# A change to a kernel

A Trainium2 kernel in raw Bass. Each change is traced through the code before it is run; then its result is given, and at the end why.

## The inputs

From the reference program:

~~~python
kernel_name = 'mk_conv_attn_hybrid_d2_conv_nhwc128_r4_942bb1'
~~~

The reference program's inputs, by name, type and shape:

~~~text
x: float32 [16, 56, 56, 32]
L0_conv_norm1_g: float32 [32]
L0_conv_norm1_b: float32 [32]
L0_conv_qkv_w: float32 [96, 32]
L0_conv_qkv_b: float32 [96]
L0_conv_out_w: float32 [32, 32]
L0_conv_out_b: float32 [32]
L0_conv_pe_table: float32 [4, 169]
L0_conv_norm2_g: float32 [32]
L0_conv_norm2_b: float32 [32]
L0_conv_mlp_w1: float32 [128, 32]
L0_conv_mlp_b1: float32 [128]
L0_conv_mlp_w2: float32 [32, 128]
L0_conv_mlp_b2: float32 [32]
L1_attn_Wq: float32 [32, 32]
L1_attn_bq: float32 [32]
L1_attn_Wk: float32 [32, 32]
L1_attn_bk: float32 [32]
L1_attn_Wv: float32 [32, 32]
L1_attn_bv: float32 [32]
L1_ffn_gate_w: float32 [16, 32]
L1_ffn_gate_b: float32 [16]
L1_ffn_weight1: float32 [16, 33, 128]
L1_ffn_weight2: float32 [16, 129, 32]
~~~

## The kernel

This version passes the check below. Parts that the changes do not touch are left out, as marked.

~~~python
from contextlib import ExitStack
import numpy as np
import concourse.bass as bass
from concourse import mybir
F32 = mybir.dt.float32
F16 = mybir.dt.float16
BF16 = mybir.dt.bfloat16
ALU = mybir.AluOpType
ACT = mybir.ActivationFunctionType
AX_X = mybir.AxisListType.X
B, H, W, C = 16, 56, 56, 32
S = H * W
WS, SHIFT, NH = 7, 3, 4
HD = C // NH
HIDDEN = 4 * C
L = WS * WS
GB = 4
G = B // GB
NC = H // WS
CT = WS * W
NU = W // WS // 2
# ... lines 22 to 26 left out
TL = S - (NT - 1) * T
KN = 448
NK = S // KN
QC = 4 * T
NQ = -(-S // QC)
# ... lines 32 to 37 left out
VS_GN = VS_BV + 2 + 2 * G
# ... lines 39 to 45 stand in the diff
NCONST = _at
def shape_constants():
    p = np.arange(128)
    c = np.zeros((128, NCONST), np.float32)
    def put(name, value):
        at, w = CONST[name]
        c[:, at:at + w] = value
    same = (p[:, None] // C == p[None, :] // C).astype(np.float32)
    put("ident", np.eye(128))
# ... lines 55 to 62 stand in the diff
    put("lo_q", -(p[:, None] // C == 1).astype(np.float32))
    put("lo_k", -(p[:, None] // C == 2).astype(np.float32))
# ... lines 65 to 67 left out
def conv_attention_moe(nc, a, cst_d, out):
    ctx = ExitStack()
    with ctx:
        ctx.enter_context(nc.allow_non_contiguous_dma("small weights, token rows"))
        def sb(name, shape, dt=F32):
            return ctx.enter_context(nc.sbuf_tensor(name, shape, dt))
        def sem(name):
            return ctx.enter_context(nc.semaphore(name))
# ... lines 76 to 84 stand in the diff
        wsmall = sb("wsmall", [128, 5, GB, C])
        w1raw = sb("w1raw", [128, GB, C])
# ... lines 87 to 92 stand in the diff
        wqr = sb("wqr", [96, 3, C])
        wkr = sb("wkr", [96, 3, C])
        wva = sb("wva", [96, 65])
        gateb = sb("gateb", [128, 1])
        relb = sb("relb", [128, NH, L])
        relr = sb("relr", [128, NH, L])
        gn = sb("gn", [128, G, 4])
# ... lines 100 to 108 left out
        def carve(n, parts=128):
            v = arena[0:parts, at[0]:at[0] + n]
            at[0] += n
            assert at[0] <= ARENA
            return v
        xin = carve(GB * SP * C, PI).rearrange("p (b n c) -> p b n c", b=GB, c=C)
        xin2 = carve(2 * GB * SP * C, PI).rearrange("p (i n b c) -> p i n b c", i=2, b=GB, c=C)
# ... lines 116 to 124 stand in the diff
        ex = carve(2 * GB * NH * L).rearrange("p (i n) -> p i n", i=2)
        pr = carve(2 * GB * NH * 64).rearrange("p (i n) -> p i n", i=2)
        mx = carve(4 * GB * NH).rearrange("p (i n) -> p i n", i=4)
# ... lines 128 to 134 stand in the diff
        rt = carve(CT)
# ... lines 136 to 168 left out
        ps = ctx.enter_context(nc.psum_tensor("ps", [128, 8, 512], F32))
        def cv(name, parts=128, at_=0):
            o, w = CONST[name]
            return cst[at_:at_ + parts, o:o + w]
        G1, B1N, QB, KB, VB, OB, G2, B2N, M2B, M1B = range(10)
        BK, BV, BO, B1, BKH, BQM, SQM = 0, 1, 2, 3, 4, 8, 12
        s_cst = sem("constants_loaded")
        s_w = sem("weights_loaded")
        s_bias = sem("relative_bias_loaded")
        s_clear = sem("cleared")
        s_vec = sem("setup_vector_steps")
        s_wt = sem("weights_transposed")
        s_wb = sem("bias_products")
        s_xin = sem("input_loaded")
        s_xt = sem("input_transposed")
        s_xorder = sem("input_ordered")
        s_xe = sem("input_evacuated")
        s_gsd = sem("groupnorm_std")
# ... lines 187 to 195 stand in the diff
        moe = {n: sem("moe_" + n) for n in (
# ... lines 197 to 202 stand in the diff
            return v.rearrange("(n o) -> n o", o=1)
        def image(g, row, rows):
            return ximg[:, bass.ds(g * HALO + row, rows), :]
# ... lines 206 to 250 left out
        def _(sp):
# ... lines 252 to 317 left out
            for h in range(B // PB):
                sp.wait_ge(moe["add"], NT * (h + 1))
                for k in range(PB * h, PB * (h + 1)):
                    b = (k - 1) % B
                    sp.dma_start(out_d[b, 0:(NT - 1) * T, :].rearrange("(t p) c -> p t c", p=T), tok[:, k, 0:NT - 1, :])\
                      .then_inc(moe["stored"], 16)
                    sp.dma_start(out_d[b, (NT - 1) * T:S, :], tok[0:TL, k, NT - 1, :]).then_inc(moe["stored"], 16)
            sp.wait_ge(moe["stored"], 32 * B)
        @block.gpsimd
        def _(pool):
# ... lines 328 to 331 left out
            pool.memset(half[:, :], -0.5).then_inc(s_clear, 1)
# ... lines 333 to 355 stand in the diff
                k, rows = len(chunk_tiles(c)), tile_rows(4 * c)
                i = (NQ * p + c) % 2
                pool.wait_ge(att["o"], b * NQ + c + 1)
                pool.tensor_tensor(oa[0:rows, i, 0:k, :], oa[0:rows, i, 0:k, :], ob[0:rows, i, 0:k, :], ALU.add)\
                    .then_inc(att["sum"], 1)
                pool.wait_ge(att["sum"], b * NQ + c + 1)
# ... lines 362 to 364 left out
            def normalize_slot(b):
                k = 0 if isinstance(b, int) and b == B else b
                pool.wait_ge(att["ln"], b * 5 + 5)
                pool.tensor_tensor(lnv[:, 4, :], lnv[:, 3, :], half[:, :], ALU.pow).then_inc(s_pow, 1)
                pool.wait_ge(s_pow, b + 1)
                pool.tensor_tensor(xf[:, :, bass.ds(k, 1), :].rearrange("p t o c -> p (t o) c"), lnc[:, :, :],
                                   lnv[:, 4, :].rearrange("p (t o) -> p t o", o=1).broadcast_to([128, NT, C]),
                                   ALU.mult).then_inc(att["xf"], 1)
# ... lines 373 to 397 left out
        def _(act):
# ... lines 399 to 407 left out
            for g in range(G):
                act.wait_ge(s_xin, 16 * (g + 1))
                if g >= 2:
                    act.wait_ge(s_xt, NK * (g - 1))
# ... lines 412 to 467 stand in the diff
                    act.wait_ge(att["prod"], b * (2 * NK) + n + 1)
                    act.activation(hi[0:96, n % 2, :], ps[0:96, bank, 0:KN], ACT.Copy).then_inc(att["hi"], 1)
                elif kind == "value":
                    p = par(b)
                    act.wait_ge(att["vprod"], b * NV + n + 1)
                    k = min(7, NT - 7 * n)
                    if n == NV - 1:
                        k -= 1
                        src = ps[0:TL, bank, 65 * k:65 * (k + 1)]
                        act.activation(vh[p][0:TL, NT - 1, 0:C + 1], src[:, 0:C + 1], ACT.Copy)
                        act.activation(res[p][0:TL, NT - 1, :], src[:, C + 1:65], ACT.Copy)
                    src = ps[:, bank, 0:65 * k].rearrange("p (t n) -> p t n", n=65)
                    act.activation(vh[p][:, 7 * n:7 * n + k, 0:C + 1], src[:, :, 0:C + 1], ACT.Copy)
                    act.activation(res[p][:, 7 * n:7 * n + k, :], src[:, :, C + 1:65], ACT.Copy).then_inc(att["vcopy"], 1)
# ... lines 482 to 535 left out
        def _(dve):
            steps = [0]
            def step(ins, wait=True):
                steps[0] += 1
                ins.then_inc(s_vec, 1)
                if wait:
                    dve.wait_ge(s_vec, steps[0])
            def bcast(v, n):
                return v.rearrange("p (o c) -> p o c", o=1).broadcast_to([v.shape[0], n, v.shape[1]])
# ... lines 545 to 559 left out
            for i in range(3):
                dve.tensor_tensor(wbd[:, i, :].rearrange("p (j c) -> p j c", j=GB), bcast(wrep[:, i, :], GB), mask("blk4", C),
                                  ALU.mult)
# ... lines 563 to 578 stand in the diff
            dve.wait_ge(s_wb, 1)
            dve.tensor_scalar(bv[:, 16:17], ps[:, 4, 0:1], pv[:, QB:QB + 1], float(HD) ** -0.5, ALU.add, ALU.mult)
            dve.tensor_scalar(bv[:, SQM:SQM + GB], cv("blk4"), float(HD) ** -0.5, None, ALU.mult)
            dve.tensor_scalar(bv[:, BK:BK + 1], ps[:, 4, 1:2], pv[:, KB:KB + 1], None, ALU.add)
            dve.tensor_scalar(bv[:, B1:B1 + 1], ps[:, 5, 0:1], pv[:, M1B:M1B + 1], None, ALU.add)
            step(dve.tensor_scalar(bv[:, BV:BV + 1], ps[:, 4, 2:3], pv[:, VB:VB + 1], None, ALU.add))
            assert steps[0] == VS_BV
# ... lines 586 to 592 stand in the diff
                img = ximg[:, g * HALO:(g + 1) * HALO, :].rearrange("p r c -> p (r c)")
# ... lines 594 to 602 left out
                step(dve.bn_aggr(gn[:, g, 0:2], bns[:, :, :].rearrange("p c s -> p (c s)")))
            assert steps[0] == VS_GN
# ... lines 605 to 676 stand in the diff
            dve.memset(xr[32:33, :], 1.0)
# ... lines 678 to 681 left out
            def consume(b, p, kind, n, j, done):
                bank = 4 + j % 2
                if kind == "proj":
                    dst, m = (q2[p], "lo_q") if n < NK else (k2[p], "lo_k")
                    cols = slice(KN * (n % NK), KN * (n % NK) + KN)
                    dve.wait_ge(att["hi"], b * (2 * NK) + n + 1)
                    dve.scalar_tensor_tensor(dst[0:96, cols], hi[0:96, n % 2, :], cv(m, 96), ps[0:96, bank, 0:KN],
                                             ALU.mult, ALU.add).then_inc(att["ring"], 1)
                elif kind == "value":
                    dve.wait_ge(att["vcopy"], b * NV + n + 1)
# ... lines 692 to 699 left out
                else:
# ... lines 701 to 706 left out
                    if m == NK - 1:
                        dve.wait_ge(att["ring"], done)
                        at_ = 4 * ((NQ * p + c) % 2) + i
# ... lines 710 to 737 left out
                dve.tensor_reduce(lnv[:, 0, :], tb, AX_X, ALU.add).then_inc(att["ln"], 1)
                dve.wait_ge(att["ln"], b * 5 + 1)
                dve.tensor_scalar(lnv[:, 1, :], lnv[:, 0, :], 1.0 / C, None, ALU.mult).then_inc(att["ln"], 1)
# ... lines 741 to 745 left out
                dve.tensor_tensor(lnq[:, :, :], lnc[:, :, :], lnc[:, :, :], ALU.mult).then_inc(att["ln"], 1)
# ... lines 747 to 749 left out
                dve.tensor_scalar(lnv[:, 3, :], lnv[:, 2, :], 1.0 / C, 1e-5, ALU.mult, ALU.add).then_inc(att["ln"], 1)
# ... lines 751 to 778 left out
            for h in range(B // PB):
# ... lines 780 to 811 left out
                for t in range(NT):
# ... lines 813 to 815 left out
                    dve.tensor_tensor(v, v, ps[0:rows, 3 + t % 4, 0:PB * C].rearrange("p (b c) -> p b c", b=PB), ALU.add)\
                       .then_inc(moe["add"], 1)
        @block.tensor
        def _(pe):
            def ident(n):
# ... lines 821 to 827 left out
            pe.transpose(ps[:, 6, 0:C], w2raw[:, :], ident(C)).then_inc(s_wt, 1)
            pe.wait_ge(s_vec, VS_FOLD)
            for i in range(3):
# ... lines 831 to 837 stand in the diff
                for n in range(NK):
                    if g:
                        pe.wait_ge(s_xe, NK * (g - 1) + n + 1)
                    for j in range(4):
                        k = 4 * n + j
                        last = pe.transpose(ps[:, n, PI * j:PI * (j + 1)], xin2[:, g % 2, k].rearrange("p b c -> p (b c)"), ident(PI))
# ... lines 844 to 924 stand in the diff
                    pe.wait_ge(att["ring"], done)
# ... lines 926 to 931 left out
                elif kind == "value":
# ... lines 933 to 936 left out
                    last.then_inc(att["vprod"], 1)
# ... lines 938 to 942 left out
            def max_row(b, p, c):
# ... lines 944 to 946 left out
                for t in chunk_tiles(c):
                    rows, i = tile_rows(t), t % 4
                    at_ = 4 * ((NQ * p + c) % 2) + i
# ... lines 950 to 952 left out
            def second_pass(b, p, x):
                c, tiles, _ = steps2[x]
# ... lines 955 to 964 left out
            def values(b, p, x):
                c, tiles, _ = steps2[x]
                if rests_v[x]:
                    pe.wait_ge(att["rest_v"], b * rests_v[-1] + rests_v[x])
                if rests_p[x]:
                    pe.wait_ge(att["rest_p"], b * rests_p[-1] + rests_p[x])
                if x == first_of[c] and c:
                    pe.wait_ge(att["o"], b * NQ + c)
                for t, at_ in tiles:
                    for q in chunk_tiles(c):
                        rows, i = tile_rows(q), q % 4
                        o = ps[0:rows, 6, 65 * i:65 * i + 65]
                        cols = slice(at_ + T * i, at_ + T * i + rows)
                        pe.matmul(o, pk[:, x % DEPTH, cols].bitcast(BF16)[:, 1::2], vh[p][:, t, 0:65],
                                  start=(t == 0 and i == 0), stop=False, skip_group_check=True)
                        last = pe.matmul(o[:, 0:33], pl[:, x % DEPTH, cols], vh[p][:, t, 0:33], start=False,
                                         stop=(t == NT - 1), skip_group_check=True)
                last.then_inc(att["av"], 1)
# ... lines 983 to 1086 left out
~~~

## The check

Each version is built for the chip and then run in the instruction-level simulator with its race detector on. The run must end, and the outputs must be finite and agree with the reference within bounds. A version can fail by a data race, a semaphore race, a deadlock, NaN or inf, wrong values, a read of memory that it has not written, or a refusal by the build. The simulator fills memory that was never written with NaN and refuses most reads of bytes that still belong to an earlier tile.

## Change 1, to the kernel above

~~~diff
--- before.py
+++ after.py
@@ -39,7 +39,7 @@
 VS_STAGE0 = VS_GN + 2
 CONST = {}
 _at = 0
-for _n, _w in (("ident", 128), ("negident", 128), ("center", 128), ("mean", 128), ("vmask", 128), ("blk4", GB),
+for _n, _w in (("ident", 128), ("negident", 128), ("center", 128), ("mean", 128), ("vhead", 2 * C), ("blk4", GB),
                ("head4", NH), ("blk8", PB), ("lo_q", 1), ("lo_k", 1), ("one", 8), ("eps", 1)):
     CONST[_n] = (_at, _w)
     _at += _w
@@ -55,8 +55,8 @@
     put("negident", -np.eye(128))
     put("mean", same / C)
     put("center", np.eye(128) - same / C)
-    h, pair, ch = np.meshgrid(np.arange(2), np.arange(2), np.arange(C), indexing="ij")
-    put("vmask", ((ch // HD) == 2 * pair + h).reshape(1, 128))
+    pair, ch = np.meshgrid(np.arange(2), np.arange(C), indexing="ij")
+    put("vhead", (ch // HD).reshape(1, -1) == 2 * pair.reshape(1, -1) + p[:, None] // 64)
     put("blk4", p[:, None] // C == np.arange(GB)[None, :])
     put("head4", (p[:, None] % C) // HD == np.arange(NH)[None, :])
     put("blk8", p[:, None] // E == np.arange(PB)[None, :])
@@ -76,9 +76,7 @@
         xa_d = nc.dram_tensor("xa_scratch", (B * C, S), F32, kind="Internal").ap()
         res_d = nc.dram_tensor("res_scratch", (B * C, S), F32, kind="Internal").ap()
         cst = sb("cst", [128, NCONST])
-        wp = sb("wp", [128, 3 * 128])
-        wvm = sb("wvm", [128, 4, C])
-        wv = sb("wv", [128, 2, GB, 64])
+        wp = sb("wp", [128, 4 * 128])
         w1t = sb("w1t", [128, HIDDEN])
         w1f = sb("w1f", [128, GB, HIDDEN])
         w2t = sb("w2t", [128, C])
@@ -87,6 +85,7 @@
         w2raw = sb("w2raw", [C, HIDDEN])
         wrep = sb("wrep", [128, 5, C])
         wbd = sb("wbd", [128, 3, 128])
+        wsum = sb("wsum", [128, GB])
         wgate = sb("wgate", [128, GB, E])
         pv = sb("pv", [128, 16])
         bv = sb("bv", [128, 17])
@@ -116,9 +115,10 @@
         at[0] = 0
         xg = carve(CT)
         sq = carve(CT)
-        sd = carve(CT)
-        rs = carve(CT)
-        xn = carve(CT)
+        sd = carve(3 * CT).rearrange("p (k n) -> p k n", k=3)
+        rs = carve(3 * CT).rearrange("p (k n) -> p k n", k=3)
+        xn = carve(2 * CT).rearrange("p (i n) -> p i n", i=2)
+        xn2 = carve(CT)
         qz = carve(GB * CT).rearrange("p (j n) -> p j n", j=GB)
         kz = carve(NH * CT).rearrange("p (h n) -> p h n", h=NH)
         sc = carve(2 * GB * NH * L).rearrange("p (i n) -> p i n", i=2)
@@ -128,7 +128,6 @@
         pt = carve(2 * 8 * 113).rearrange("p (i n) -> p i n", i=2)
         vs = carve(2 * GB * 128).rearrange("p (i n) -> p i n", i=2)
         oc = carve(CT)
-        o2 = carve(CT)
         gh = carve(GB * CT).rearrange("p (j n) -> p j n", j=GB)
         t1 = carve(CT)
         xa = carve(CT)
@@ -187,9 +186,9 @@
         s_clear2 = sem("attention_cleared")
         s_pow = sem("pow_steps")
         conv = {n: sem("conv_" + n) for n in (
-            "xg", "center", "square", "var", "std", "rstd", "norm", "qk", "kz", "score", "vprod", "bias", "max", "sub",
-            "exp", "sum", "rsum", "prob", "ptrans", "pcopy_a", "pcopy_b", "vcopy", "av", "oc", "oproj", "o2", "hid",
-            "gelu", "y", "t1", "rt", "stored")}
+            "xg", "qz", "kz", "score", "vprod", "bias", "max", "sub", "exp", "sum", "rsum", "prob", "ptrans", "pcopy_a",
+            "pcopy_b", "vcopy", "av", "oc", "hid", "gelu", "y", "t1", "rt", "stored")}
+        ln = [{n: sem(f"norm{k + 1}_{n}") for n in ("center", "square", "var", "std", "rstd", "norm")} for k in range(3)]
         att = {n: sem("attn_" + n) for n in (
             "load", "prod", "hi", "vprod", "vcopy", "score1", "mxp", "maxall", "mrow", "mcopy", "score2", "exp",
             "av", "rden", "o", "tok", "ln", "ss", "xf", "ring", "rest_v", "rest_p", "sum")}
@@ -197,6 +196,7 @@
             "xft", "xftc_v", "xftc_a", "logit", "logitc", "top", "exp", "mk", "mt", "mtc_v", "mtc_a", "pool", "poolc",
             "hid", "gelu", "out", "outc", "outt", "bdo", "scat", "add", "weights", "stored")}
         block = ctx.enter_context(nc.Block())
+        VB_, PT_, XB, YB, ZB = 2, 3, 5, 6, 7
         x_d = a["x"].rearrange("b h w c -> b (h w) c")
         out_d = out.rearrange("b h w c -> b (h w) c")
         def col(v):
@@ -333,23 +333,45 @@
             pool.memset(tok[:, 0, :, :], 0.0).then_inc(s_clear, 1)
             pool.memset(tok[:, 1:B, NT - 1, :], 0.0).then_inc(s_clear, 1)
             pool.wait_ge(s_clear, 5)
-            with pool.Fori(0, G * NC) as it:
-                for u in range(NU + 1):
-                    if u < NU:
-                        i = u % 2
-                        pool.wait_ge(conv["max"], it * NU + u + 1)
-                        s3 = sc[0:113, i, :].rearrange("p (m k) -> p m k", k=L)
-                        pool.tensor_tensor(s3, s3, mx[0:113, i, :].rearrange("p (m o) -> p m o", o=1)
-                                           .broadcast_to([113, GB * NH, L]), ALU.subtract).then_inc(conv["sub"], 1)
-                    if u >= 1:
-                        i = (u - 1) % 2
-                        pool.wait_ge(conv["rsum"], it * NU + u)
-                        if u >= 3:
-                            pool.wait_ge(conv["ptrans"], it * (2 * NU) + 2 * (u - 2))
-                        pool.tensor_tensor(pr[0:113, i, :].rearrange("p (m k) -> p m k", k=64)[:, :, 0:L],
-                                           ex[0:113, i, :].rearrange("p (m k) -> p m k", k=L),
-                                           mx[0:113, 2 + i, :].rearrange("p (m o) -> p m o", o=1)
-                                           .broadcast_to([113, GB * NH, L]), ALU.mult).then_inc(conv["prob"], 1)
+            def subtract(v, u):
+                i = u % 2
+                pool.wait_ge(conv["max"], v + 1)
+                s3 = sc[0:113, i, :].rearrange("p (m k) -> p m k", k=L)
+                pool.tensor_tensor(s3, s3, mx[0:113, i, :].rearrange("p (m o) -> p m o", o=1)
+                                   .broadcast_to([113, GB * NH, L]), ALU.subtract).then_inc(conv["sub"], 1)
+            def probabilities(v, u):
+                i = u % 2
+                pool.wait_ge(conv["rsum"], v + 1)
+                pool.tensor_tensor(pr[0:113, i, :].rearrange("p (m k) -> p m k", k=64)[:, :, 0:L],
+                                   ex[0:113, i, :].rearrange("p (m k) -> p m k", k=L),
+                                   mx[0:113, 2 + i, :].rearrange("p (m o) -> p m o", o=1)
+                                   .broadcast_to([113, GB * NH, L]), ALU.mult).then_inc(conv["prob"], 1)
+            def residual(n):
+                pool.wait_ge(ln[2]["norm"], n + 1)
+                if not (isinstance(n, int) and n == 0):
+                    pool.wait_ge(conv["stored"], n * 32)
+                pool.tensor_tensor(rt[:, :], t1[:, :], xa[:, :], ALU.add).then_inc(conv["rt"], 1)
+            def chunk(it, post=True, pre=True):
+                for u in range(NU):
+                    v = it * NU + u
+                    if u + 1 < NU or pre:
+                        probabilities(v + 1, u + 1)
+                    if u == 0 and post:
+                        residual(it - 2)
+                    if u + 2 < NU or pre:
+                        subtract(v + 2, u + 2)
+            subtract(0, 0)
+            probabilities(0, 0)
+            subtract(1, 1)
+            chunk(0, post=False)
+            chunk(1, post=False)
+            with pool.Fori(0, G * NC // 2 - 2) as i:
+                chunk(i * 2 + 2)
+                chunk(i * 2 + 3)
+            chunk(G * NC - 2)
+            chunk(G * NC - 1, pre=False)
+            residual(G * NC - 2)
+            residual(G * NC - 1)
             def slot(b):
                 return 0 if isinstance(b, int) and b == B - 1 else b + 1
             def tokens(b, p, c):
@@ -412,56 +434,100 @@
                 act.activation(xin2[:, g % 2], xin.rearrange("p b n c -> p n b c"), ACT.Copy).then_inc(s_xorder, 1)
             act.wait_ge(s_vec, VS_GN)
             act.activation(gn[:, :, 2], gn[:, :, 1], ACT.Sqrt, bias=cv("eps")[:, 0:1]).then_inc(s_gsd, 1)
-            def layer_norm(it, k):
-                act.wait_ge(conv["center"], it * 3 + k)
-                act.activation(sq[:, :], ps[:, 7, 0:CT], ACT.Square).then_inc(conv["square"], 1)
-                act.wait_ge(conv["var"], it * 3 + k)
-                act.activation(sd[:, :], ps[:, 5, 0:CT], ACT.Sqrt, bias=cv("eps")[:, 0:1]).then_inc(conv["std"], 1)
-            def values_and_exp(it, u):
-                i = u % 2
-                act.wait_ge(conv["vprod"], it * NU + u + 1)
-                if u >= 2:
-                    act.wait_ge(conv["av"], it * NU + u - 1)
-                act.activation(vs[0:113, i, :], ps[0:113, 7, :], ACT.Copy)\
-                   .then_inc(conv["vcopy"], 1)
-                act.wait_ge(conv["sub"], it * NU + u + 1)
-                if u >= 2:
-                    act.wait_ge(conv["prob"], it * NU + u - 1)
-                act.activation(ex[0:113, i, :], sc[0:113, i, :], ACT.Exp).then_inc(conv["exp"], 1)
-            def probs_a(it, u):
-                i = u % 2
-                act.wait_ge(conv["ptrans"], it * (2 * NU) + 2 * u + 1)
-                if u >= 2:
-                    act.wait_ge(conv["av"], it * NU + u - 1)
-                act.activation(pt[:, i, 0:4 * 113].rearrange("p (n q) -> p n q", q=113),
-                               ps[:, 4, :].rearrange("p (n q) -> p n q", q=128)[:, :, 0:113], ACT.Copy)\
+            def square(n, k, bank, bias=None):
+                act.wait_ge(ln[k]["center"], n + 1)
+                if bias is None:
+                    act.activation(sq[:, :], ps[:, bank, 0:CT], ACT.Square).then_inc(ln[k]["square"], 1)
+                else:
+                    act.activation(sq[:, :], ps[:, bank, 0:CT], ACT.Square, bias=bias).then_inc(ln[k]["square"], 1)
+            def root(n, k):
+                act.wait_ge(ln[k]["var"], n + 1)
+                act.activation(sd[:, k, :], ps[:, ZB, 0:CT], ACT.Sqrt, bias=cv("eps")[:, 0:1]).then_inc(ln[k]["std"], 1)
+            def exponentials(v, u):
+                act.wait_ge(conv["sub"], v + 1)
+                act.activation(ex[0:113, u % 2, :], sc[0:113, u % 2, :], ACT.Exp).then_inc(conv["exp"], 1)
+            def probs_a(v, u):
+                act.wait_ge(conv["ptrans"], 2 * v + 1)
+                act.activation(pt[:, u % 2, 0:4 * 113].rearrange("p (n q) -> p n q", q=113),
+                               ps[:, PT_, :].rearrange("p (n q) -> p n q", q=128)[:, :, 0:113], ACT.Copy)\
                    .then_inc(conv["pcopy_a"], 1)
-            with act.Fori(0, G * NC) as it:
-                layer_norm(it, 1)
-                act.wait_ge(conv["qk"], it * 2 + 1)
+            def weighted_copy(v, u):
+                act.wait_ge(conv["av"], v + 1)
+                at_ = 4 * C * 2 + 2 * L * (u % 2)
+                act.activation(oc[:, :].rearrange("p (r w c) -> p w r c", r=WS, c=WS)[:, 2 * u:2 * u + 2],
+                               ps[:, VB_, at_:at_ + 2 * L].rearrange("p (w r c) -> p w r c", r=WS, c=WS), ACT.Copy)\
+                   .then_inc(conv["oc"], 1)
+            def queries(n):
+                act.wait_ge(conv["qz"], n * 2 + 1)
                 for j in range(GB):
-                    act.activation(qz[:, j, :], ps[:, 4, 0:CT], ACT.Identity, bias=bv[:, BQM + j:BQM + j + 1],
+                    act.activation(qz[:, j, :], ps[:, YB, 0:CT], ACT.Identity, bias=bv[:, BQM + j:BQM + j + 1],
                                    scale=bv[:, SQM + j:SQM + j + 1])
-                act.wait_ge(conv["qk"], it * 2 + 2)
+            def keys(n):
+                act.wait_ge(conv["qz"], n * 2 + 2)
                 for h in range(NH):
-                    last = act.activation(kz[:, h, :], ps[:, 5, 0:CT], ACT.Identity, bias=bv[:, BKH + h:BKH + h + 1],
+                    last = act.activation(kz[:, h, :], ps[:, ZB, 0:CT], ACT.Identity, bias=bv[:, BKH + h:BKH + h + 1],
                                           scale=cv("head4")[:, h:h + 1])
                 last.then_inc(conv["kz"], 1)
-                values_and_exp(it, 0)
-                for u in range(1, NU):
-                    values_and_exp(it, u)
-                    probs_a(it, u - 1)
-                probs_a(it, NU - 1)
-                act.wait_ge(conv["av"], it * NU + NU)
-                act.activation(oc[:, :].rearrange("p (r w c) -> p w r c", r=WS, c=WS),
-                               ps[:, 6, 0:CT].rearrange("p (w r c) -> p w r c", r=WS, c=WS), ACT.Copy)\
-                   .then_inc(conv["oc"], 1)
-                act.wait_ge(conv["oproj"], it + 1)
-                act.activation(o2[:, :], ps[:, 4, 0:CT], ACT.Identity, bias=bv[:, BO:BO + 1]).then_inc(conv["o2"], 1)
-                layer_norm(it, 2)
-                act.wait_ge(conv["hid"], it + 1)
-                act.activation(gh[:, :, :], ps[:, 0:GB, 0:CT], ACT.Gelu, bias=bv[:, B1:B1 + 1]).then_inc(conv["gelu"], 1)
-                layer_norm(it, 3)
+            def gelu(n, j):
+                act.wait_ge(conv["hid"], n * GB + j + 1)
+                act.activation(gh[:, j, :], ps[:, (XB, XB, XB, YB)[j], 0:CT], ACT.Gelu, bias=bv[:, B1:B1 + 1])\
+                   .then_inc(conv["gelu"], 1)
+            def chunk(it, post=True, pre=True):
+                v, n = it * NU, it - 1
+                if post:
+                    weighted_copy(v - 1, NU - 1)
+                    square(n, 1, XB, bv[:, BO:BO + 1])
+                probs_a(v, 0)
+                exponentials(v + 1, 1)
+                if post:
+                    root(n, 1)
+                if pre:
+                    square(it + 1, 0, YB)
+                weighted_copy(v, 0)
+                if pre:
+                    root(it + 1, 0)
+                probs_a(v + 1, 1)
+                exponentials(v + 2, 2)
+                if post:
+                    gelu(n, 0)
+                weighted_copy(v + 1, 1)
+                if post:
+                    gelu(n, 1)
+                if pre:
+                    queries(it + 1)
+                probs_a(v + 2, 2)
+                if pre:
+                    keys(it + 1)
+                exponentials(v + 3, 3)
+                weighted_copy(v + 2, 2)
+                if post:
+                    gelu(n, 2)
+                    gelu(n, 3)
+                    square(n, 2, YB)
+                probs_a(v + 3, 3)
+                if pre:
+                    exponentials(v + 4, 0)
+                if post:
+                    root(n, 2)
+            square(0, 0, YB)
+            root(0, 0)
+            queries(0)
+            keys(0)
+            exponentials(0, 0)
+            chunk(0, post=False)
+            chunk(1)
+            with act.Fori(0, G * NC // 2 - 2) as i:
+                chunk(i * 2 + 2)
+                chunk(i * 2 + 3)
+            chunk(G * NC - 2)
+            chunk(G * NC - 1, pre=False)
+            weighted_copy(G * NC * NU - 1, NU - 1)
+            square(G * NC - 1, 1, XB, bv[:, BO:BO + 1])
+            root(G * NC - 1, 1)
+            for j in range(GB):
+                gelu(G * NC - 1, j)
+            square(G * NC - 1, 2, YB)
+            root(G * NC - 1, 2)
             def split_or_copy(b, kind, n, j):
                 bank = 4 + j % 2
                 if kind == "proj":
@@ -563,16 +629,15 @@
             dve.tensor_tensor(wp[:, 256:384].rearrange("p (j c) -> p j c", j=GB), bcast(wrep[:, 3, :], GB), mask("blk4", C),
                               ALU.mult)
             dve.tensor_tensor(wgate[:, :, :], bcast(wrep[:, 4, 0:E], GB), mask("blk4", E), ALU.mult)
-            dve.scalar_tensor_tensor(wvm[:, :, :],
-                                     cv("vmask").rearrange("p (n c) -> p n c", c=C), pv[:, G1:G1 + 1],
-                                     bcast(wrep[:, 2, :], 4), ALU.mult, ALU.mult)
             for j in range(GB):
                 dve.tensor_scalar(w1f[:, j, :], w1t[:, :], pv[:, G2:G2 + 1], cv("blk4")[:, j:j + 1], ALU.mult, ALU.mult)
             step(dve.tensor_copy(wva[64:96, C + 1:65], cv("ident", 32, 64)[:, 64:96]))
-            for j in range(GB):
-                dve.tensor_scalar(wv[:, :, j, :], wvm[:, :, :].rearrange("p (h a) c -> p h (a c)", h=2),
-                                  cv("blk4")[:, j:j + 1], None, ALU.mult)
+            wo = wp[:, 256:384].rearrange("p (j c) -> p j c", j=GB)
+            dve.tensor_reduce(wsum[:, :], wo, AX_X, ALU.add)
             step(dve.memset(wva[C:C + 1, C:C + 1], 1.0))
+            dve.scalar_tensor_tensor(wo, wsum[:, :].rearrange("p (j o) -> p j o", o=1).broadcast_to([128, GB, C]),
+                                     -1.0 / C, wo, ALU.mult, ALU.add)
+            dve.tensor_scalar(wp[:, 384:512], wbd[:, 2, :], pv[:, G1:G1 + 1], None, ALU.mult)
             step(dve.tensor_scalar(wp[:, 0:256], wbd[:, 0:2, :].rearrange("p i c -> p (i c)"), pv[:, G1:G1 + 1], None,
                                    ALU.mult))
             assert steps[0] == VS_FOLD
@@ -586,7 +651,7 @@
             dve.tensor_scalar(bv[:, BQM:BQM + GB], cv("blk4"), bv[:, 16:17], None, ALU.mult)
             dve.tensor_scalar(bv[:, BKH:BKH + NH], cv("head4"), bv[:, BK:BK + 1], None, ALU.mult)
             dve.wait_ge(s_wb, 2)
-            step(dve.tensor_scalar(bv[:, BO:BO + 1], ps[:, 4, 3:4], pv[:, OB:OB + 1], None, ALU.add))
+            step(dve.tensor_copy(bv[:, BO:BO + 1], ps[:, 4, 3:4]))
             dve.wait_ge(s_bias, 16 * 2 * L)
             step(dve.tensor_copy(relb[:, :, :], relr[:, :, ::-1]))
             for g in range(G):
@@ -605,72 +670,123 @@
             dve.wait_ge(s_gsd, 1)
             step(dve.reciprocal(gn[:, :, 3], gn[:, :, 2]))
             dve.memset(pr[:, :, :], 0.0)
-            dve.memset(ps[:, 7, :], 0.0)
-            step(dve.memset(ps[:, 0:4, :], 0.0))
+            step(dve.memset(ps[:, 0:VB_ + 1, :], 0.0))
             assert steps[0] == VS_STAGE0
-            def bias_and_max(it, u):
+            def place(n):
+                return n // NC, n % NC
+            def group_norm(n):
+                g, c = place(n)
+                mean = gn[:, bass.ds(g, 1), 0]
+                rstd = gn[:, bass.ds(g, 1), 3]
+                xg3 = xg[:, :].rearrange("p (r c) -> p r c", c=W)
+                src = image(g, c * WS, WS)
+                dve.tensor_scalar(xg3[:, :, SHIFT:W], src[:, :, 0:W - SHIFT], mean, rstd, ALU.subtract, ALU.mult)
+                dve.tensor_scalar(xg3[:, :, 0:SHIFT], src[:, :, W - SHIFT:W], mean, rstd, ALU.subtract, ALU.mult)\
+                   .then_inc(conv["xg"], 1)
+            def bias_and_max(v, u):
                 i = u % 2
-                dve.wait_ge(conv["score"], it * NU + u + 1)
-                if u >= 2:
-                    dve.wait_ge(conv["exp"], it * NU + u - 1)
-                s4 = sc[0:113, i, :].rearrange("p (j n) -> p j n", j=GB)
-                dve.tensor_tensor(s4, ps[0:113, 0:GB, 0:NH * L],
-                                  bcast(relb[0:113, :, :].rearrange("p h k -> p (h k)"), GB), ALU.add)\
-                   .then_inc(conv["bias"], 1)
-                dve.wait_ge(conv["bias"], it * NU + u + 1)
+                dve.wait_ge(conv["score"], v + 1)
+                dve.tensor_tensor(sc[0:113, i, :].rearrange("p (b j n) -> p b j n", b=2, j=2),
+                                  ps[0:113, 0:2, 0:2 * NH * L].rearrange("p b (j n) -> p b j n", j=2),
+                                  relb[0:113, :, :].rearrange("p (b j h) k -> p b j (h k)", b=1, j=1)
+                                  .broadcast_to([113, 2, 2, NH * L]), ALU.add).then_inc(conv["bias"], 1)
+                dve.wait_ge(conv["bias"], v + 1)
                 dve.tensor_reduce(mx[0:113, i, :], sc[0:113, i, :].rearrange("p (m k) -> p m k", k=L), AX_X, ALU.max)\
                    .then_inc(conv["max"], 1)
-            def sums(it, u):
+            def sums(v, u):
                 i = u % 2
-                dve.wait_ge(conv["exp"], it * NU + u + 1)
+                dve.wait_ge(conv["exp"], v + 1)
                 dve.tensor_reduce(mx[0:113, 2 + i, :], ex[0:113, i, :].rearrange("p (m k) -> p m k", k=L), AX_X, ALU.add)\
                    .then_inc(conv["sum"], 1)
-                dve.wait_ge(conv["sum"], it * NU + u + 1)
+                dve.wait_ge(conv["sum"], v + 1)
                 dve.reciprocal(mx[0:113, 2 + i, :], mx[0:113, 2 + i, :]).then_inc(conv["rsum"], 1)
-            def probs_b(it, u):
-                i = u % 2
-                dve.wait_ge(conv["ptrans"], it * (2 * NU) + 2 * u + 2)
-                if u >= 2:
-                    dve.wait_ge(conv["av"], it * NU + u - 1)
-                dve.tensor_copy(pt[:, i, 4 * 113:8 * 113].rearrange("p (n q) -> p n q", q=113),
-                                ps[:, 5, :].rearrange("p (n q) -> p n q", q=128)[:, :, 0:113]).then_inc(conv["pcopy_b"], 1)
-            def normalize(it, k, dst):
-                dve.wait_ge(conv["std"], it * 3 + k)
-                dve.reciprocal(rs[:, :], sd[:, :]).then_inc(conv["rstd"], 1)
-                dve.wait_ge(conv["rstd"], it * 3 + k)
-                if k == 1:
+            def probs_b(v, u):
+                dve.wait_ge(conv["ptrans"], 2 * v + 2)
+                dve.tensor_copy(pt[:, u % 2, 4 * 113:8 * 113].rearrange("p (n q) -> p n q", q=113),
+                                ps[:, PT_ + 1, :].rearrange("p (n q) -> p n q", q=128)[:, :, 0:113])\
+                   .then_inc(conv["pcopy_b"], 1)
+            def values_copy(v, u):
+                dve.wait_ge(conv["vprod"], v + 1)
+                dve.tensor_tensor(vs[0:113, u % 2, :].rearrange("p (m a c) -> p m a c", a=2, c=C),
+                                  ps[0:113, VB_, 0:2 * GB * C].rearrange("p (m a c) -> p m a c", a=1, c=C)
+                                  .broadcast_to([113, 2 * GB, 2, C]),
+                                  cv("vhead", 113).rearrange("p (m a c) -> p m a c", m=1, a=2)
+                                  .broadcast_to([113, 2 * GB, 2, C]), ALU.mult).then_inc(conv["vcopy"], 1)
+            def normalize(n, k, bank, dst):
+                dve.wait_ge(ln[k]["std"], n + 1)
+                dve.reciprocal(rs[:, k, :], sd[:, k, :]).then_inc(ln[k]["rstd"], 1)
+                dve.wait_ge(ln[k]["rstd"], n + 1)
+                src = ps[:, bank, 0:CT]
+                if k == 0:
                     def rows(v):
                         return v.rearrange("p (r w c) -> p r w c", r=WS, c=WS)
-                    dve.tensor_tensor(dst[:, :].rearrange("p (w r c) -> p r w c", r=WS, c=WS), rows(ps[:, 7, 0:CT]),
-                                      rows(rs[:, :]), ALU.mult).then_inc(conv["norm"], 1)
+                    last = dve.tensor_tensor(dst.rearrange("p (w r c) -> p r w c", r=WS, c=WS), rows(src),
+                                             rows(rs[:, k, :]), ALU.mult)
+                elif k == 1:
+                    last = dve.scalar_tensor_tensor(dst, src, bv[:, BO:BO + 1], rs[:, k, :], ALU.add, ALU.mult)
                 else:
-                    dve.tensor_tensor(dst[:, :], ps[:, 7, 0:CT], rs[:, :], ALU.mult).then_inc(conv["norm"], 1)
-            with dve.Fori(0, G) as g:
-                with dve.Fori(0, NC) as c:
-                    it = g * NC + c
-                    mean = gn[:, bass.ds(g, 1), 0]
-                    rstd = gn[:, bass.ds(g, 1), 3]
-                    xg3 = xg[:, :].rearrange("p (r c) -> p r c", c=W)
-                    src = image(g, c * WS, WS)
-                    dve.tensor_scalar(xg3[:, :, SHIFT:W], src[:, :, 0:W - SHIFT], mean, rstd, ALU.subtract, ALU.mult)
-                    dve.tensor_scalar(xg3[:, :, 0:SHIFT], src[:, :, W - SHIFT:W], mean, rstd, ALU.subtract, ALU.mult)\
-                       .then_inc(conv["xg"], 1)
-                    normalize(it, 1, xn)
-                    bias_and_max(it, 0)
-                    for u in range(NU):
-                        if u + 1 < NU:
-                            bias_and_max(it, u + 1)
-                        sums(it, u)
-                        probs_b(it, u)
-                    normalize(it, 2, xn)
-                    dve.wait_ge(conv["y"], it + 1)
-                    dve.scalar_tensor_tensor(t1[:, :], ps[:, 6, 0:CT], pv[:, M2B:M2B + 1],
-                                             image(g, c * WS + SHIFT, WS).rearrange("p r c -> p (r c)"), ALU.add, ALU.add)\
-                       .then_inc(conv["t1"], 1)
-                    dve.wait_ge(conv["stored"], it * 32)
-                    normalize(it, 3, xa)
-                    dve.wait_ge(conv["norm"], it * 3 + 3)
-                    dve.tensor_tensor(rt[:, :], t1[:, :], xa[:, :], ALU.add).then_inc(conv["rt"], 1)
+                    last = dve.tensor_tensor(dst, src, rs[:, k, :], ALU.mult)
+                last.then_inc(ln[k]["norm"], 1)
+            def attention_norm(n):
+                if not (isinstance(n, int) and n == 0):
+                    dve.wait_ge(conv["stored"], n * 32)
+                normalize(n, 2, YB, xa[:, :])
+            def skip_connection(n):
+                g, c = place(n)
+                if not (isinstance(n, int) and n == 0):
+                    dve.wait_ge(conv["rt"], n)
+                dve.wait_ge(conv["y"], n + 1)
+                dve.scalar_tensor_tensor(t1[:, :], ps[:, ZB, 0:CT], pv[:, M2B:M2B + 1],
+                                         image(g, c * WS + SHIFT, WS).rearrange("p r c -> p (r c)"), ALU.add, ALU.add)\
+                   .then_inc(conv["t1"], 1)
+            def chunk(it, p, post=True, pre=True, norm=True):
+                v, n = it * NU, it - 1
+                values_copy(v + 1, 1)
+                if pre:
+                    group_norm(it + 1)
+                if norm:
+                    attention_norm(it - 2)
+                probs_b(v, 0)
+                sums(v + 1, 1)
+                bias_and_max(v + 2, 2)
+                if post:
+                    normalize(n, 1, XB, xn2[:, :])
+                values_copy(v + 2, 2)
+                probs_b(v + 1, 1)
+                if pre:
+                    normalize(it + 1, 0, YB, xn[:, 1 - p, :])
+                sums(v + 2, 2)
+                bias_and_max(v + 3, 3)
+                values_copy(v + 3, 3)
+                probs_b(v + 2, 2)
+                sums(v + 3, 3)
+                if pre:
+                    bias_and_max(v + 4, 0)
+                if post:
+                    skip_connection(n)
+                if pre:
+                    values_copy(v + 4, 0)
+                probs_b(v + 3, 3)
+                if pre:
+                    sums(v + 4, 0)
+                    bias_and_max(v + 5, 1)
+            group_norm(0)
+            normalize(0, 0, YB, xn[:, 0, :])
+            bias_and_max(0, 0)
+            values_copy(0, 0)
+            sums(0, 0)
+            bias_and_max(1, 1)
+            chunk(0, 0, post=False, norm=False)
+            chunk(1, 1, norm=False)
+            with dve.Fori(0, G * NC // 2 - 2) as i:
+                chunk(i * 2 + 2, 0)
+                chunk(i * 2 + 3, 1)
+            chunk(G * NC - 2, 0)
+            chunk(G * NC - 1, 1, pre=False)
+            attention_norm(G * NC - 2)
+            normalize(G * NC - 1, 1, XB, xn2[:, :])
+            skip_connection(G * NC - 1)
+            attention_norm(G * NC - 1)
             dve.wait_ge(conv["stored"], 32 * G * NC)
             dve.memset(xr[32:64, :], 0.0).then_inc(s_vec, 1)
             dve.wait_ge(s_vec, VS_STAGE0 + 1)
@@ -831,7 +947,8 @@
                 pe.matmul(ps[:, 4, i:i + 1], wbd[:, i, :], pv[:, B1N:B1N + 1], start=True, stop=True)
             pe.matmul(ps[:, 5, 0:1], w1t[0:C, :], pv[0:C, B2N:B2N + 1], start=True, stop=True).then_inc(s_wb, 1)
             pe.wait_ge(s_vec, VS_BV)
-            pe.matmul(ps[:, 4, 3:4], wp[:, 256:384], bv[:, BV:BV + 1], start=True, stop=True).then_inc(s_wb, 1)
+            pe.matmul(ps[:, 4, 3:4], wp[:, 256:384], bv[:, BV:BV + 1], start=True, stop=False)
+            pe.matmul(ps[:, 4, 3:4], cv("center"), pv[:, OB:OB + 1], start=False, stop=True).then_inc(s_wb, 1)
             pe.wait_ge(s_vec, VS_BV + 1)
             for g in range(G):
                 pe.wait_ge(s_xorder, g + 1)
@@ -844,81 +961,158 @@
                     last.then_inc(s_xt, 1)
             pe.wait_ge(s_vec, VS_STAGE0)
             pe.wait_ge(s_clear, 5)
-            def layer_norm(it, k, src):
-                pe.matmul(ps[:, 7, 0:CT], cv("center"), src[:, :], start=True, stop=True).then_inc(conv["center"], 1)
-                pe.wait_ge(conv["square"], it * 3 + k)
-                pe.matmul(ps[:, 5, 0:CT], cv("mean"), sq[:, :], start=True, stop=True).then_inc(conv["var"], 1)
-            def scores(it, u):
-                if u:
-                    pe.wait_ge(conv["bias"], it * NU + u)
+            def variance(n, k):
+                pe.wait_ge(ln[k]["square"], n + 1)
+                pe.matmul(ps[:, ZB, 0:CT], cv("mean"), sq[:, :], start=True, stop=True).then_inc(ln[k]["var"], 1)
+            def scores(v, u):
+                if not (isinstance(v, int) and v == 0):
+                    pe.wait_ge(conv["bias"], v)
                 for hf in range(2):
                     w = slice(L * (2 * u + hf), L * (2 * u + hf + 1))
                     for j in range(GB):
-                        last = pe.matmul(ps[64 * hf:64 * hf + L, j, 0:NH * L], qz[:, j, w], kz[:, :, w], start=True,
-                                         stop=True)
+                        last = pe.matmul(ps[64 * hf:64 * hf + L, j // 2, NH * L * (j % 2):NH * L * (j % 2 + 1)],
+                                         qz[:, j, w], kz[:, :, w], start=True, stop=True)
                 last.then_inc(conv["score"], 1)
-                if u:
-                    pe.wait_ge(conv["vcopy"], it * NU + u)
+            def values(v, u, p):
+                if not (isinstance(v, int) and v < 2):
+                    pe.wait_ge(conv["oc"], v - 1)
+                elif v == 1:
+                    pe.wait_ge(conv["vcopy"], 1)
                 for hf in range(2):
                     w = slice(L * (2 * u + hf), L * (2 * u + hf + 1))
                     for hh in range(2):
-                        last = pe.matmul(ps[64 * hh:64 * hh + L, 7, 256 * hf:256 * hf + 256], xn[:, w],
-                                         wv[:, hh, :, :].rearrange("p j n -> p (j n)"), start=True, stop=True)
+                        last = pe.matmul(ps[64 * hh:64 * hh + L, VB_, 128 * hf:128 * hf + 128], xn[:, p, w],
+                                         wp[:, 384:512], start=True, stop=True)
                 last.then_inc(conv["vprod"], 1)
-            def transposes(it, u):
+            def transposes(v, u):
                 i = u % 2
-                pe.wait_ge(conv["prob"], it * NU + u + 1)
+                pe.wait_ge(conv["prob"], v + 1)
                 for k in range(2):
-                    pe.wait_ge(conv[("pcopy_a", "pcopy_b")[k]], it * NU + u)
+                    if not (isinstance(v, int) and v == 0):
+                        pe.wait_ge(conv[("pcopy_a", "pcopy_b")[k]], v)
                     for n in range(4):
                         m = 4 * k + n
-                        last = pe.transpose(ps[:, 4 + k, 128 * n:128 * n + 113], pr[0:113, i, 128 * m:128 * m + 128],
+                        last = pe.transpose(ps[:, PT_ + k, 128 * n:128 * n + 113], pr[0:113, i, 128 * m:128 * m + 128],
                                             ident(113))
                     last.then_inc(conv["ptrans"], 1)
-            def weighted_values(it, u):
+            def weighted_values(v, u, more):
                 i = u % 2
-                pe.wait_ge(conv["pcopy_a"], it * NU + u + 1)
-                pe.wait_ge(conv["pcopy_b"], it * NU + u + 1)
-                pe.wait_ge(conv["vcopy"], it * NU + u + 1)
+                pe.wait_ge(conv["pcopy_a"], v + 1)
+                pe.wait_ge(conv["pcopy_b"], v + 1)
+                pe.wait_ge(conv["vcopy"], v + 1 + more)
                 for hf in range(2):
                     for pair in range(2):
                         for j in range(GB):
-                            w = 2 * u + hf
-                            v = 256 * hf + 64 * j + C * pair
+                            w = 2 * (u % 2) + hf
+                            s_ = 256 * hf + 64 * j + C * pair
                             q = 113 * (2 * j + pair) + 64 * hf
-                            last = pe.matmul(ps[C * j:C * (j + 1), 6, L * w:L * (w + 1)], vs[0:113, i, v:v + C],
-                                             pt[0:113, i, q:q + L], start=(pair == 0), stop=(pair == 1),
-                                             skip_group_check=True)
+                            last = pe.matmul(ps[C * j:C * (j + 1), VB_, 2 * GB * C + L * w:2 * GB * C + L * (w + 1)],
+                                             vs[0:113, i, s_:s_ + C], pt[0:113, i, q:q + L], start=(pair == 0),
+                                             stop=(pair == 1), skip_group_check=True)
                 last.then_inc(conv["av"], 1)
-            with pe.Fori(0, G * NC) as it:
-                pe.wait_ge(conv["xg"], it + 1)
-                pe.wait_ge(conv["norm"], it * 3)
-                layer_norm(it, 1, xg)
-                pe.wait_ge(conv["norm"], it * 3 + 1)
-                pe.matmul(ps[:, 4, 0:CT], wp[:, 0:128], xn[:, :], start=True, stop=True).then_inc(conv["qk"], 1)
-                pe.matmul(ps[:, 5, 0:CT], wp[:, 128:256], xn[:, :], start=True, stop=True).then_inc(conv["qk"], 1)
-                pe.wait_ge(conv["kz"], it + 1)
-                scores(it, 0)
-                for u in range(NU):
-                    if u + 1 < NU:
-                        scores(it, u + 1)
-                    transposes(it, u)
-                    weighted_values(it, u)
-                pe.wait_ge(conv["oc"], it + 1)
-                pe.matmul(ps[:, 4, 0:CT], wp[:, 256:384], oc[:, :], start=True, stop=True).then_inc(conv["oproj"], 1)
-                pe.wait_ge(conv["o2"], it + 1)
-                layer_norm(it, 2, o2)
-                pe.wait_ge(conv["norm"], it * 3 + 2)
+            def out_projection(n):
+                pe.wait_ge(conv["oc"], n * NU + NU)
+                pe.matmul(ps[:, XB, 0:CT], wp[:, 256:384], oc[:, :], start=True, stop=True).then_inc(ln[1]["center"], 1)
+            def hidden(n, j):
+                pe.wait_ge(ln[1]["norm"], n + 1)
+                if j in (1, 2):
+                    pe.wait_ge(conv["gelu"], n * GB + j)
+                pe.matmul(ps[:, (XB, XB, XB, YB)[j], 0:CT], w1f[:, j, :], xn2[:, :], start=True, stop=True)\
+                  .then_inc(conv["hid"], 1)
+            def mlp_out(n):
                 for j in range(GB):
-                    last = pe.matmul(ps[:, j, 0:CT], w1f[:, j, :], xn[:, :], start=True, stop=True)
-                last.then_inc(conv["hid"], 1)
-                pe.wait_ge(conv["gelu"], it + 1)
-                for j in range(GB):
-                    last = pe.matmul(ps[C * j:C * (j + 1), 6, 0:CT], w2t[:, :], gh[:, j, :], start=True, stop=True)
+                    pe.wait_ge(conv["gelu"], n * GB + j + 1)
+                    last = pe.matmul(ps[C * j:C * (j + 1), ZB, 0:CT], w2t[:, :], gh[:, j, :], start=True, stop=True)
                 last.then_inc(conv["y"], 1)
-                pe.wait_ge(conv["t1"], it + 1)
-                layer_norm(it, 3, t1)
-            pe.wait_ge(conv["norm"], 3 * G * NC)
+            def center_window(n):
+                pe.wait_ge(conv["xg"], n + 1)
+                pe.matmul(ps[:, YB, 0:CT], cv("center"), xg[:, :], start=True, stop=True).then_inc(ln[0]["center"], 1)
+            def center_sum(n):
+                pe.wait_ge(conv["t1"], n + 1)
+                pe.matmul(ps[:, YB, 0:CT], cv("center"), t1[:, :], start=True, stop=True).then_inc(ln[2]["center"], 1)
+            def project(n, p):
+                pe.wait_ge(ln[0]["norm"], n + 1)
+                pe.matmul(ps[:, YB, 0:CT], wp[:, 0:128], xn[:, p, :], start=True, stop=True).then_inc(conv["qz"], 1)
+                pe.matmul(ps[:, ZB, 0:CT], wp[:, 128:256], xn[:, p, :], start=True, stop=True).then_inc(conv["qz"], 1)
+            def chunk(it, p, post=True, pre=True, norm=True):
+                v, n = it * NU, it - 1
+                if post:
+                    out_projection(n)
+                values(v + 1, 1, p)
+                transposes(v, 0)
+                if post:
+                    if norm:
+                        pe.wait_ge(ln[2]["std"], n)
+                    variance(n, 1)
+                scores(v + 2, 2)
+                if pre:
+                    if norm:
+                        pe.wait_ge(ln[2]["norm"], n)
+                    center_window(it + 1)
+                weighted_values(v, 0, 1)
+                if pre:
+                    if post:
+                        pe.wait_ge(ln[1]["std"], n + 1)
+                    variance(it + 1, 0)
+                values(v + 2, 2, p)
+                transposes(v + 1, 1)
+                if post:
+                    hidden(n, 0)
+                scores(v + 3, 3)
+                weighted_values(v + 1, 1, 1)
+                if pre:
+                    project(it + 1, 1 - p)
+                if post:
+                    hidden(n, 1)
+                values(v + 3, 3, p)
+                transposes(v + 2, 2)
+                weighted_values(v + 2, 2, 1)
+                if post:
+                    hidden(n, 2)
+                if pre:
+                    pe.wait_ge(conv["kz"], it + 2)
+                    scores(v + 4, 0)
+                elif norm:
+                    pe.wait_ge(ln[2]["norm"], n)
+                if post:
+                    hidden(n, 3)
+                    mlp_out(n)
+                if pre:
+                    values(v + 4, 0, 1 - p)
+                if post:
+                    center_sum(n)
+                transposes(v + 3, 3)
+                if post:
+                    variance(n, 2)
+                if pre:
+                    scores(v + 5, 1)
+                weighted_values(v + 3, 3, int(pre))
+            center_window(0)
+            variance(0, 0)
+            project(0, 0)
+            pe.wait_ge(conv["kz"], 1)
+            scores(0, 0)
+            values(0, 0, 0)
+            scores(1, 1)
+            chunk(0, 0, post=False, norm=False)
+            chunk(1, 1, norm=False)
+            with pe.Fori(0, G * NC // 2 - 2) as i:
+                chunk(i * 2 + 2, 0)
+                chunk(i * 2 + 3, 1)
+            chunk(G * NC - 2, 0)
+            chunk(G * NC - 1, 1, pre=False)
+            n = G * NC - 1
+            out_projection(n)
+            pe.wait_ge(ln[2]["std"], n)
+            variance(n, 1)
+            for j in range(GB):
+                if j == 3:
+                    pe.wait_ge(ln[2]["norm"], n)
+                hidden(n, j)
+            mlp_out(n)
+            center_sum(n)
+            variance(n, 2)
+            pe.wait_ge(ln[2]["norm"], G * NC)
             def produce(b, p, kind, n, j, done):
                 bank = 4 + j % 2
                 if not (isinstance(done, int) and done <= 0):
~~~

### Trace

1. The diff, in order.
- CONST: `vmask` (128) becomes `vhead` (64).
- SBUF: `wvm`, `wv` and `o2` go. `wp` gets 512 columns and `wsum` is new. `sd` and `rs` get three slots, `xn` two, and `xn2` is new.
- Semaphores: `qk`, `oproj`, `o2` and the shared norm set go. `qz` and `ln[0..2]` are new.
- Banks: scores 0-1, values and weighted values 2, transposes 3-4, XB=5, YB=6, ZB=7.
- Pool, ACT, DVE and PE: software-pipelined chunks. `rt` moves to Pool.
- Setup: `wo` is centred and `BO` comes from two matmuls.

2. Setup. `wsum` reduces `wo`, then `step(dve.memset(wva...` waits before `scalar_tensor_tensor(wo, wsum..., -1.0 / C, wo` reads it. The result is `wo` minus its mean over output channels per block, the centring that `center` applied. There are still three steps before `VS_FOLD`. `BO` = centred `wo`ᵀ·`BV` + center·`OB`, `start=True, stop=False` then `start=False, stop=True`, with nothing between in bank 4. `square` and `normalize(n, 1...)` both add it. The algebra closes.

3. Value mask. `vs` column is 256hf+64j+32pair+c, so m=4hf+j and a=pair. PSUM source column is 128hf+32j+c, the same m. `vhead` is head == 2·pair + p//64, the old rule. Operands have three free dims (8,2,32), one from PSUM. The bias add has (2,2,196), also three.

4. Unwritten bytes? Score and value matmuls write rows 0-48 and 64-112, while DVE reads 0:113. `dve.memset(ps[:, 0:VB_ + 1, :], 0.0)` covers banks 0-2. Transposes write all 128 rows of 113 columns. `pr` pads are zeroed by `memset(pr)`. Closed.

5. Bank 2 is shared by PE, ACT and DVE. Can two meet?
- values(v+1) waits `oc` ≥ v, so copy v-1 is finished.
- weighted(v) waits `vcopy` ≥ v+2, so DVE has left.
- values(v+2) waits `oc` ≥ v+1.
- First trips: values(0) follows the memset through `VS_STAGE0`; values(1) waits `vcopy` ≥ 1; values(2) waits `oc` ≥ 1.
- Last: weighted(127) has `more`=0 and waits `vcopy` ≥ 128, the full count.
The accesses alternate strictly. Accumulation: pair 0 starts and pair 1 adds in the same quadrant and columns, with no other start there between. The Trainium skill, in its PSUM page, makes a start clear bits over bank × quadrant; no group is open across one.

6. ZB in middle chunk it=10, n=9, v=40.
- variance(9,1) follows `ln[2]["std"]` ≥ 9, so root(8,2) has read.
- variance(11,0) waits `ln[1]["std"]` ≥ 10.
- project(11) waits `ln[0]["norm"]` ≥ 12, past root(11,0).
- mlp_out(9) follows `kz` ≥ 12, so `keys` has read.
- variance(9,2) follows center_sum, which waits `t1` ≥ 10, so `y` has been read.
In chunk 1, `norm=False`: the previous ZB reader is keys(1), ended by `kz` ≥ 2. Closed.

7. YB: center_window(11) waits `ln[2]["norm"]` ≥ 9; project(11) waits norm 12; hidden(9,3) follows `kz` ≥ 12; center_sum(9) follows all four gelus. In the last chunk `elif norm` supplies the norm wait. The tail waits at j == 3 for `ln[2]["norm"]` ≥ 31, given by `attention_norm(G*NC-2)`. XB: hidden 0 waits norm, hidden 1 and 2 wait gelu, and the next out_projection follows mlp_out.

8. The removed wait of Pool on `ptrans`: can prob(v+1) overwrite `pr` while transposes(v-1) reads? It waits `rsum` ≥ v+2, from sums(v+1), which stands after probs_b(v), which waits `ptrans` ≥ 2v+2. Closed for every u, including sums(v+4) after probs_b(v+3).

9. Removed `av` waits. `pt` on ACT: probs_a(v) stands after copy v-1, whose `av` wait covers weighted(v-2). On DVE, probs_b(v) waits transposes(v), issued after weighted(v-1) on PE; the TensorE page says matmuls complete in program order. `vs`: values(v+1) is issued after weighted(v-1). Closed.

10. `sc`, `ex`, `mx`. bias(v+2) follows sums(v), which waited `exp` ≥ v+1, itself after sub(v). exp(v+2) waits sub(v+2), which Pool issues after prob(v+1). The GPSIMD page warns that cores do not wait for each other, but each core keeps its own order and an instruction completes when all cores have, so the later increment covers the earlier read. sums(v+2) follows exp(v+2), thus prob(v) is done with `mx[2+i]`.

11. Single buffers. `sq`: each square follows the preceding root, whose `var` wait ends the read. `qz` and `kz`: project(it+1) stands after scores(v+3), and ACT writes after `qz`. `oc`: copy v waits weighted(v), after out_projection(n). `xn[1-p]`: its write follows values_copy(v+2), after the last old-side values and project. `xn2`: DVE passed `y` in the prior chunk. `gh`: gelu(n,0) follows hidden(n,0), after mlp_out(n-1). `xg`: normalize(it,0) precedes group_norm(it+1).

12. `t1`, `xa`, `rt`. skip(n) waits `rt` ≥ n, so residual(n-1) has read `t1`; center_sum(n-1) ended before norm. attention_norm(n) waits `stored` ≥ 32n and residual(n) the same. The store lines are left out; an increment of 32 per chunk matches the final 32·G·NC. Whether those lines name a removed semaphore is not shown.

13. Deadlock, chunk it=10. transposes(40) needs prob 41, from the prior chunk. exp(41) needs sub 42, issued in the prior Pool chunk. sums(41) then lets Pool do prob(41), then residual(8), which needs attention_norm(8), placed before sums(41), then sub(42), which needs bias(42) after scores(42). center_window(11) needs group_norm(11) and attention_norm(8), both early. gelu(9,1) needs hidden(9,1), after project(11), which needs normalize(11,0), after probs_b(41): all available. queries, keys, scores(44), hidden 3, mlp_out, skip(9), center_sum, square 2, transposes(43), variance, scores(45), weighted(43) follow in turn. skip(9) needs residual(8), already passed. No cycle.
- Chunk 0: scores(1) needs bias 1, then exp(0) and prob(0) run. No post work.
- Pool `chunk(1, post=False)` matches DVE `norm=False`; residual(0) comes in chunk 2.
- Tail: attention_norm(30), normalize(31,1), skip(31) with `rt` ≥ 31 from residual 30, attention_norm(31), then residual 31. They meet.

14. Build. Arena growth is 5·392·4 = 7840 B; `ARENA` and its total are left out, so the sum cannot be formed. `place(n)` applies `//` and `%` to a loop expression; no printed line confirms or denies the lowering. Semaphores grow from 32 to 42 in this group.

15. Weighing. No printed line yields a race, a cycle or a wrong index. The riskiest access is the shared bank 2, closed by `pe.wait_ge(conv["vcopy"], v + 1 + more)` and `pe.wait_ge(conv["oc"], v - 1)`, and for the first trips by the waits listed in step 5. What remains is the unseen arena limit, the store lines and the division of a register value. The forecast is a pass.

Verdict before the run: it passes the check (chance of passing: 80 in 100).

### Result

The version passed the check.

## Why change 1 passed

A near version failed with a data race:

~~~text
PsumBankConflict: PSUM bank conflict (core 0): PE WRITE(ps) and the earlier DVE READ(ps) both use PSUM bank 2, partitions 0-31, and nothing orders them: the earlier instruction is DVE instruction #113 and engine PE is only synchronized with DVE instructions through #111.
Prior Instruction I-3834 : DVE TensorTensor wait:S[conv_vprod]>=1 out=[dt.float32@arena_set+14504:[[21600, 113], [1, 512]]] in=[dt.float32@ps_set+1024:[[4096, 113], [32, 8], [0, 2], [1, 32]], dt.float32@cst_set+512:[[603, 113], [0, 8], [1, 64]]] op=AluOpType.mult  update:S[conv_vcopy]++1
[cut]
~~~

From that version to this one:

~~~diff
--- before.py
+++ after.py
@@ -977,4 +977,6 @@
                 if not (isinstance(v, int) and v < 2):
                     pe.wait_ge(conv["oc"], v - 1)
+                elif v == 1:
+                    pe.wait_ge(conv["vcopy"], 1)
                 for hf in range(2):
                     w = slice(L * (2 * u + hf), L * (2 * u + hf + 1))
~~~

The weakest place is PSUM bank 2, where PE writes value products and weighted sums, DVE reads the products and ACT reads the sums. In steady state `values(v)` waits `conv["oc"]` ≥ v-1. That count implies `weighted_values(v-2)`, which had waited `conv["vcopy"]` ≥ v, so the copy of v-1 is finished.

At v = 1 no weighted sum and no `oc` exist yet, so this chain gives nothing. The passing version has `elif v == 1: pe.wait_ge(conv["vcopy"], 1)`.

The near version differs only in lacking those two lines. Its message names the DVE TensorTensor that waits `conv_vprod` ≥ 1 and increments `conv_vcopy`, which is `values_copy(0, 0)`. PE knew DVE only through #111, while this reader is #113. That bound likely comes from the `bias` wait in `scores(1, 1)`. The PE writer is not printed; it is likely `values(1, 1, 0)` in the first chunk.

The deciding rule is in the message and in the PSUM page of the Trainium skill: two engines on the same bank and quadrant must be ordered. Later values are covered by `pe.wait_ge(conv["vcopy"], v + 1 + more)` together with `oc`.

On a chip. No chip run of this version is shown, and a pass in the simulator leaves that open.

The trace in hindsight. The forecast was right. Step 5 decided it: it lists "values(1) waits `vcopy` ≥ 1" as a separate first-trip case, exactly the wait whose absence raced. It does not spell out that steady-state `oc` carries the earlier `vcopy` wait, but its listed counts give that chain. Steps 12 and 14 left the store lines, the arena limit and the loop-expression division open, because the deciding lines or builder behaviour were not printed. The pass settles all three for the build and simulator, including whether a removed semaphore name survived there.

To carry over. When software-pipelining engines over one PSUM bank, check the first trips separately: a wait that is covered in steady state through another semaphore may have no covering event before the pipeline fills.
